# A change to a kernel

A Trainium2 kernel in raw Bass. Each change is traced through the code before it is run; then its result is given, and at the end why.

## The inputs

The reference program's inputs, by name, type and shape:

~~~text
L0_attn_x: float32 [4, 1024, 256]
L0_attn_W_theta: float32 [64, 256]
L0_attn_W_phi: float32 [64, 256]
L0_attn_W_g: float32 [256, 256]
L0_ffn_ln1_w: float32 [256]
L0_ffn_ln2_w: float32 [256]
L0_ffn_wqkv: float32 [384, 256]
L0_ffn_wo: float32 [256, 256]
L0_ffn_gate_w: float32 [8, 256]
L0_ffn_w13: float32 [8, 1024, 256]
L0_ffn_w2: float32 [8, 256, 512]
~~~

## The kernel

This version passes the check below. Parts that the changes do not touch are left out, as marked.

~~~python
import itertools
from collections import deque
from contextlib import ExitStack
import numpy as np
import concourse.bass as bass
from concourse import mybir
F32 = mybir.dt.float32
BF16 = mybir.dt.bfloat16
I32 = mybir.dt.int32
U32 = mybir.dt.uint32
ALU = mybir.AluOpType
ACT = mybir.ActivationFunctionType
AX = mybir.AxisListType
P = 128
NBATCH, SEQ, D = 4, 1024, 256
KD = D // P
TPB = SEQ // P
NTILE = NBATCH * TPB
LATENT = 64
NH, NKV, HD = 16, 4, 16
GRP = NH // NKV
QK = (NH + NKV) * HD
QKV = (NH + 2 * NKV) * HD
NE, TOPK, FFN = 8, 2, 512
KF = FFN // P
EPS = 1e-5
CH = 512
QR = SEQ // CH
TPR = CH // P
THETA = 10000.0
HK = NKV * HD // 2
KPARTS = (3, 2, 1)
STACK = sum(KPARTS) * HD
NMAX = 2
NPACK = 1 + GRP
MASKED = -1e38
NSTACK = 3
GROUPS = ((0,), (1,), (2,), (3,))
RW = D + 2
NOWHERE = 1 << 20
PAD_BLOCKS = 4
NBLK, NYOUT, NLABEL = 4, 3, 8
NSLOT, NGATED = 4, 4
LAST = len(GROUPS) - 1
HB = P // 2
def split_rows():
    blocks, left = [], [0]
    for gi, g in enumerate(GROUPS):
        n = left[-1] + TOPK * len(g) * SEQ
        blocks.append(-(-((n + NE * (HB - 1)) // HB) // 2) if gi == LAST else -(-(n - NE * (P - 1)) // P))
        left.append(n - blocks[-1] * P)
    return blocks, left[:-1]
NB, LEFT = split_rows()
NLEFT = max(LEFT) // P
assert all(n in (0, NLEFT * P) for n in LEFT)
MOST = 16
assert all(LEFT[gi] + len(g) * SEQ <= MOST * P for gi, g in enumerate(GROUPS))
STAGED = sum(NB[:2])
HALVES = (LEFT[LAST] + TOPK * len(GROUPS[LAST]) * SEQ + NE * (HB - 1)) // HB
SURE = -(-(LEFT[LAST] + TOPK * len(GROUPS[LAST]) * SEQ - NE * HB) // P)
NMIXED = NB[LAST] - SURE
NHALF = 2 * NMIXED
EARLIEST = sum(NB[:LAST]) - NMIXED + 2
WORK = [(gi, c) for gi in range(LAST) for c in range(NB[gi])] + [(LAST, c) for c in range(SURE)]
for i in range(NMIXED):
    WORK.insert(EARLIEST + 2 * i, (LAST, SURE + i))
MIXED_BLOCKS = range(EARLIEST, EARLIEST + 2 * NMIXED, 2)
HEAD_GROUPS = [(b, g) for b in range(NBATCH) for g in range(NKV)]
def max_units(r):
    if r:
        return [(jj, hh, 1, CH, (jj + 1) * P) for jj in range(TPR) for hh in range(GRP)]
    units = []
    for jj in range(TPR):
        w = (jj + 1) * P
        nh = GRP if jj < 2 else 2
        units += [(jj, h0, nh, w if jj < 2 else CH, w) for h0 in range(0, GRP, nh)]
    return units
def max_banks(r, u):
    return 1 if not r and max_units(r)[u][0] == 0 else 2
def heads_in(r, kt):
    n = min(GRP, CH // (CH - max(kt * P - r * CH, 0)))
    return n, range(0, GRP, n)
KEYS = ((0, 1, 2, 3), (4, 0, 5, 1, 6, 2, 7, 3))
ROOMY = (NBATCH - 1) * NKV * sum(map(len, KEYS))
def probs_of(m):
    return m % 3 if m < ROOMY else m % 2
def probs_before(m):
    return [n for n in range(max(m - 3, 0), m) if probs_of(n) == probs_of(m)][-1:]
def all_scored(b, g, r, kt):
    return ("score", b, g, r, kt, heads_in(r, kt)[1][-1])
RSQRT_STEPS = 11
NORM1_STEPS, NORM2_STEPS, NORM3_STEPS = RSQRT_STEPS + 2, RSQRT_STEPS + 5, RSQRT_STEPS + 1
HALF = TPB // 2
def gram_steps(b):
    return KD if b else TPB
PROJECT_DUE = ((-900, -800), (-2, 24), (8, 36), (20, 48))
def route_steps(gi):
    return 14, 3 + 1 + 3 + 2 * (gi > 0) + 4 + (12 if gi == LAST else 13) + 6 + 14 * (gi > 0), 3 + 7 * (gi == LAST)
def scatter_steps(gi):
    return new_rows(gi) + [("scatter", gi, TOPK, c) for c in range(NLEFT * (gi > 0))]
def new_rows(gi):
    return [("scatter", gi, s, c) for s in range(TOPK) for c in range(len(GROUPS[gi]) * TPB)]
LATENCY, COLD, FIRST_ROWS = 0.05, 0.1, 4.0
TURN, LIKE = 0.1, (2.0, 0.1)
DRAIN = {"PE": 0.15, "DVE": 0.08, "ACT": 0.11, "POOL": 0.04, "SP": 0.1}
LANDING = {"load_x": 7.0, "x1_store": 5.0, "x1_load": 6.0, "split_store": 3.2, "stack": 3.5, "maxT": 2.0, "pack": 3.0, "recip_store": 3.5, "spread": 8.0, "base_store": 4.0,
           "fill": 6.0, "carry": 7.0, "w13": 8.0, "w2": 8.0, "scatter": 4.5, "fetch": 5.0, "down": 3.5}
WORK_OF = {
    "weights": (("SP", 8.5),), "pair": (("PE", 1.9), ("ACT", 0.5)), "prepare": (("DVE", 2.0),),
    "load_x": (("SP", 1.0),), "stats": (("DVE", 0.33),), "aggr": (("DVE", 0.07),), "norm1": (("DVE", 0.08),), "xn": (("ACT", 0.49),),
    "xnT": (("PE", 0.44), ("ACT", 0.49)), "square": (("PE", 1.8), ("ACT", 0.49)), "x1": (("PE", 1.77), ("DVE", 0.61)),
    "stats2": (("DVE", 0.34),), "aggr2": (("DVE", 0.07),), "norm2": (("DVE", 0.08),), "h": (("ACT", 0.49),), "hT": (("PE", 0.44), ("ACT", 0.49)),
    "v": (("PE", 1.9), ("ACT", 0.55)), "gate_wo": (("PE", 0.5), ("ACT", 0.2)), "gate_h": (("DVE", 0.13),), "k_mm": (("PE", 1.75), ("DVE", 2.03)), "q1_mm": (("PE", 1.75),), "q2_mm": (("PE", 1.75), ("DVE", 2.4)),
    "split_store": (("SP", 0.6),), "stack": (("SP", 1.25),), "maxT": (("PE", 0.15), ("DVE", 0.52), ("SP", 1.2)),
    "mask": (("POOL", 0.6),), "pack": (("SP", 3.1),), "recip": (("DVE", 0.46),), "recip_store": (("SP", 0.6),), "spread": (("SP", 2.5),),
    "norm": (("POOL", 2.3),), "xhat": (("ACT", 0.49),), "wo": (("PE", 0.9), ("DVE", 0.35)), "square_sum": (("ACT", 0.41),), "base": (("POOL", 0.62),), "base_store": (("SP", 0.6),), "x1_store": (("SP", 1.2),), "x1_load": (("SP", 1.2),),
    "norm3": (("DVE", 0.08),), "h2": (("ACT", 0.4),), "fold": (("ACT", 1.04),),
    "gate": (("DVE", 0.13),), "route": (("DVE", 0.11),), "rank": (("PE", 0.2), ("DVE", 0.3)), "weight": (("DVE", 0.1),),
    "wexp": (("ACT", 0.11),), "scatter": (("POOL", 1.3),), "carry": (("SP", 0.6),), "ids": (("POOL", 0.4),), "fill": (("SP", 0.6),), "w13": (("SP", 0.6),), "w2": (("SP", 0.6),),
    "fetch": (("SP", 0.6),), "label": (("POOL", 0.2),), "blockT": (("PE", 0.23), ("DVE", 0.4)), "gatedT": (("PE", 0.44), ("ACT", 0.49)), "stage_even": (("ACT", 0.97),), "stage_odd": (("DVE", 0.68),), "down_even": (("ACT", 0.97),), "down_odd": (("DVE", 0.68),),
    "down": (("PE", 1.73), ("DVE", 0.4), ("POOL", 1.6))}
def work_of(step):
    stage, *at = step
    if stage == "gram":
        took = ("PE", 0.865 * TPB / gram_steps(at[0]))
        return (took, ("ACT", 0.49)) if at[1] == gram_steps(at[0]) - 1 else (took,)
    if stage == "split":
        b, c, u, i = at
        return ((("DVE", 0.6) if not b else ("POOL", 1.22), ("ACT", 0.53), ("POOL", 1.13), ("ACT", 0.53), ("DVE", 0.6) if not b else ("POOL", 1.13))[i],)
    if stage == "max":
        b, g, r, u = at
        jj, h0, nh, pitch, w = max_units(r)[u]
        columns = CH + w if r else nh * w
        return ("PE", (columns + P * nh * (not r)) / 2400 + 0.01), ("DVE", (0.17 if r else 0.07) + columns / 960)
    if stage in ("score", "pv"):
        b, g, r, kt = at[:4]
        w = CH - max(kt * P - r * CH, 0)
        if stage == "score":
            n = heads_in(r, kt)[0]
            return ("PE", n * w / 2400 + 0.01), ("ACT", 0.06 + n * w / 1200)
        last = kt == KEYS[r][-1]
        return (("PE", 0.03 + w / 600), ("ACT", 0.49)) if last else (("PE", 0.03 + w / 600),)
    if stage == "up":
        took = 1.72 if at[0] < STAGED else 1.87 if mixed(at[0]) else 1.82
        return (("PE", took), ("DVE", 0.6)) if at[1] else (("PE", took), ("ACT", 0.49), ("DVE", 0.6))
    if stage == "down" and mixed(at[0]):
        return ("PE", 1.85), ("DVE", 0.4), ("POOL", 1.6 if adds(at[0] + 1) - adds(at[0]) == 1 else 5.1)
    return WORK_OF[stage]
def mixed(w):
    return w in MIXED_BLOCKS
def mixed_before(w):
    return sum(v < w for v in MIXED_BLOCKS)
COPIES = [(w, i) for w in range(STAGED, len(WORK)) for i in range(2 if mixed(w) else 1)]
def copies_of(w):
    return [n for n, (v, _) in enumerate(COPIES) if v == w]
def adds(n):
    return n + mixed_before(n) - (mixed_before(n) == NMIXED and HALVES % 2)
ENGINES = ("PE", "DVE", "ACT", "POOL", "SP")
RING = 7
IN_RING = ("pair", "xnT", "gram", "square", "x1", "hT", "v", "k_mm", "q1_mm", "q2_mm", "max", "maxT", "score", "wo", "gate_wo", "rank",
           "blockT", "up", "gatedT", "down")
WARM, WINDOW, WARM_TOOK, WARM_FROM = 0.8, 3.4, 0.22, 5.0
SPACING = 3.5
AHEAD = {"DVE": 1.7, "ACT": 1.9}
def plan():
    orders, steps, place = {e: [] for e in ENGINES}, [], {}
# ... lines 167 to 172 left out
    NEVER = 1e9
    worked = deque()
    def chunk(b, g, r):
        return (b * NKV + g) * QR + r
    def chunk_at(m):
        return m // QR // NKV, m // QR % NKV, m % QR
    pvs = [("pv", b, g, r, kt) for b, g in HEAD_GROUPS for r in range(QR) for kt in KEYS[r]]
    pv_at = {step: m for m, step in enumerate(pvs)}
    def through(b, g):
        return [all_scored(b, g, QR - 1, last_kt[-1]), ("max", b, g, QR - 1, len(max_units(QR - 1)) - 1)]
    def gated_free(w):
        if w < STAGED:
            return [("gatedT", w - 2)] if w > 1 else [pvs[ROOMY - 1]]
        return [("down", w - NGATED)] if w - NGATED >= STAGED else [("gatedT", STAGED - 2)]
    def in_order(step):
        stage, b, i = step
        first = HALF // 2 if stage == "hT" else HALF
        return [(stage, b, i - 1)] if i == first else []
# ... lines 191 to 237 left out
        if stage in ("k_mm", "q1_mm", "q2_mm"):
# ... lines 239 to 307 left out
        if stage in ("rank", "wexp"):
# ... lines 309 to 341 left out
        if stage in ("stage_even", "stage_odd"):
# ... lines 343 to 345 left out
        if stage in ("down_even", "down_odd"):
# ... lines 347 to 352 left out
    FILLS = [("fill", i) for i in range(-(-NB[LAST] // PAD_BLOCKS))]
    def spread_over(first, last, steps):
        for i, step in enumerate(steps):
            yield first + (last - first) * i / max(len(steps) - 1, 1), step
    KTS = sum((r + 1) * TPR for r in range(QR))
    WHOLE = NKV * KTS
# ... lines 359 to 364 left out
        steps += [(2, ("gram", b, i)) for i in range(gram_steps(b))] + [(2, ("square", b, i)) for i in range(2)]
# ... lines 366 to 374 left out
    def close(b):
        steps = [("gate_h", b)] + [("xhat", b, j) for j in range(TPB)]
        for j in range(TPB):
            steps += [("wo", b, j), ("square_sum", b, j)]
        steps += [("norm3", b, i) for i in range(NORM3_STEPS)]
        return steps + [("gate", b)] + [("h2", b, j) for j in range(TPB)]
    def route(gi):
        hot = route_steps(gi)[0]
        return [("route", gi, i) for i in range(hot)] + [("wexp", gi), ("rank", gi)] + [("route", gi, i) for i in range(hot, sum(route_steps(gi)))]
    def sent(gi):
        steps = []
        for step in scatter_steps(gi):
            steps += [("weight", gi, step[2])] * (step[3] == 0 and step[2] < TOPK) + [step]
        return steps
    def scores():
        for n, (b, g) in enumerate(HEAD_GROUPS):
            at = n * KTS
            for r in range(QR):
                for kt in KEYS[r]:
                    for hh in heads_in(r, kt)[1]:
                        yield at, ("score", b, g, r, kt, hh)
                    at += 1
    def masks():
        for b, g in HEAD_GROUPS:
            for r in range(QR):
                for kt in [kt for kt in KEYS[r] if kt >= r * TPR]:
                    yield pv_at["pv", b, g, r, kt], ("mask", b, g, r, kt)
    def maxima():
        for n, (b, g) in enumerate(HEAD_GROUPS):
            steps = [s for r in range(QR) for s in [("max", b, g, r, u) for u in range(len(max_units(r)))] + [("maxT", b, g, r)]]
            first = len(max_units(0)) + 1 if n == 0 else 0
            yield from spread_over(-KTS, -KTS + 2, steps[:first])
            yield from spread_over((n - 1) * KTS + KTS * (n == 0), (n - 1) * KTS + 10, steps[first:])
    def stacks():
        for n, (b, g) in enumerate(HEAD_GROUPS):
            yield from spread_over((n - 1) * KTS - 6, (n - 1) * KTS, [("stack", b, g, c, qp) for c in range(QR) for qp in range(len(KPARTS))])
    def experts():
        n, steps = len(WORK), [("blockT", 0)]
        for w in range(n + 1):
            steps += [("up", w, 0)] * (w < n) + [("gatedT", w - 1)] * (0 < w <= STAGED or mixed(w - 1)) + [("blockT", w + 1)] * (w + 1 < n)
            steps += [("up", w, 1)] * (w < n) + [("down", w - 1)] * (w > 0)
        return [(LATER + i, s) for i, s in enumerate(steps)]
    LATER = 1e5
    END = NBATCH * WHOLE
# ... lines 419 to 431 left out
    for stage in ("recip", "recip_store", "spread", "norm"):
        streams.append((iter([((b * KD + k + 1) * 2 * KTS + 3, (stage, b, k)) for b in range(NBATCH) for k in range(KD)]), False))
    for gi, g in enumerate(GROUPS):
        at = (g[-1] + 1) * WHOLE
        streams += [(spread_over(at + 12, at + 60, route(gi)), False), (iter([(LATER + 100 * (gi == LAST) if step[0] == "scatter" else at + 30, step) for step in sent(gi)]), False)]
    for b in range(NBATCH):
# ... lines 438 to 442 left out
        for i in range(5):
            streams.append((spread_over(last - 8, last + 4, [("split", b, c, u, i) for c in range(QR) for u in range(3)]), False))
        streams.append((spread_over(last - 6, last + 6, [("split_store", b, c, u) for c in range(QR) for u in range(3)]), False))
        at = (b + 1) * WHOLE
        streams.append((spread_over(at, at + 12, close(b)), False))
        streams.append((spread_over(at, at + 8, [("base", b, j) for j in range(TPB)]), False))
    per_batch = {"load_x": 1, "x1_store": 1, "x1_load": 1, "stats": TPB, "aggr": TPB, "norm1": 2 * NORM1_STEPS, "xn": TPB, "xnT": TPB // 2, "gram": 0, "square": 2, "x1": TPB // 2,
                 "stats2": TPB, "aggr2": TPB, "norm2": 2 * NORM2_STEPS, "h": TPB, "hT": TPB // 2, "v": 2, "k_mm": QR, "q1_mm": QR, "q2_mm": QR,
                 "split": 15 * QR, "split_store": 3 * QR, "xhat": TPB, "wo": TPB, "base": TPB, "square_sum": TPB, "norm3": NORM3_STEPS, "h2": TPB,
                 "gate": 1, "gate_h": 1}
    streams, lazy = [s for s, _ in streams], [late for _, late in streams]
    def seat(step):
        n = max_banks(*step[3:]) if step[0] == "max" else KD if step[:2] == ("gram", 0) else 1
        at = min(range(RING - n + 1), key=lambda i: max(empty[i:i + n]))
        return at, n
    def ready_at(step):
        ready = 0.0
        for s in needs(step):
            if s not in done:
                return None
            ready = max(ready, done[s] + LATENCY)
        return ready
    def keep_warm(until):
        while True:
            at = clock["PE"]
            while worked and worked[0][1] < until - WINDOW:
                worked.popleft()
# ... lines 470 to 472 left out
            free = [i for i in range(RING) if empty[i] + LATENCY <= at]
            if not free:
                return
            step = ("warm", count.get("warm", 0))
            count["warm"] = step[1] + 1
            orders["PE"].append(step)
            steps.append(step)
            place[step] = free[0], 1
            clock["PE"] = at + WARM_TOOK
            worked.append((at, clock["PE"]))
    heads = [next(s, None) for s in streams]
    known = [None] * len(streams)
    progress, now, sent_at, quartered = -1000.0, 0.0, 0.0, False
    while any(heads) or any(q for e in ENGINES for q in pending[e].values()):
        best = None
        picks = {}
        for engine in ENGINES:
# ... lines 490 to 506 left out
                if step[0] == "gram" and count.get("gram", 0) < sum(gram_steps(b) for b in range(step[1])) or (
                        len(step) > 1 and count.get(step[0], 0) < per_batch.get(step[0], 0) * step[1]):
# ... lines 509 to 530 left out
        for engine, pick in picks.items():
            if best is None or pick[1] < best[1][1]:
                best = engine, pick
        engine, (_, start, n, due, step, i) = best
        chain = work_of(step)
# ... lines 536 to 545 left out
        orders[engine].append(step)
        in_ring = step[0] in IN_RING
        if i == 0:
            steps.append(step)
            count[step[0]] = count.get(step[0], 0) + 1
            heads[n], known[n] = next(streams[n], None), None
            if in_ring and not (step[0] == "gram" and step[2]):
                place[step] = seat(step)
                for k in range(place[step][0], sum(place[step])):
# ... lines 555 to 557 left out
        else:
            pending[engine][step[0]].pop(0)
            backlog[engine] -= chain[i][1]
        if i + 1 < len(chain):
            following = chain[i + 1][0]
            queue = pending[following].setdefault(step[0], [])
            queue.append((end + DRAIN[engine] + LATENCY, min(due, 0.0) if due >= LATER else due, step, i + 1))
            if step[0] == "up":
                queue.sort(key=lambda part: part[2])
            backlog[following] += chain[i + 1][1]
        else:
            done[step] = end + DRAIN[engine] + (FIRST_ROWS if step == ("load_x", 0) else LANDING.get(step[0], 0.0))
        if in_ring and engine in ("DVE", "ACT") and all(e not in ("DVE", "ACT") for e, _ in chain[i + 1:]):
            for s in [("gram", step[1], 0)] if step[0] == "gram" else [step, ("q1_mm", *step[1:])] if step[0] == "q2_mm" else [step]:
                for k in range(place[s][0], sum(place[s])):
                    empty[k] = end + DRAIN[engine]
    assert not any(heads)
    return orders, steps, place
class Queue:
    def __init__(self, engine, sem):
        self.engine, self.sem, self.passed = engine, sem, {}
    def wait_ge(self, name, n):
        if n > self.passed.get(name, 0):
            self.passed[name] = n
            self.engine.wait_ge(self.sem[name], n)
def slot(name, depth, m, parts=1):
    return f"{name}{m % depth}", 16 * parts * (m // depth + 1)
def mega_kernel(nc, x, wtheta, wphi, wgT, ln1, ln2, wqkvT, wo, woT, gateT, w13T, w2T,
                rope_q, rope_k, eye, tri, ids, out):
    with ExitStack() as ctx:
        orders, steps, place = plan()
        nth, last = {}, {}
        for step in steps:
            last[step[0]] = nth[step] = last.get(step[0], 0) + 1
        def sb(name, shape, dt=F32):
            return ctx.enter_context(nc.sbuf_tensor(name, shape, dt))[:]
        def carve(mem, sizes):
            at, views = 0, []
            for n in sizes:
                views.append(mem[:, at:at + n])
                at += n
            assert at <= mem.shape[1], (at, mem.shape)
            return views
        def grid(view, a):
            return view.rearrange("p (a b) -> p a b", a=a)
# ... lines 603 to 606 left out
        xn, xnT = [grid(v, TPB) for v in sets[0:2]], [grid(v, KD) for v in sets[2:4]]
        h, hT = xn, xnT
        gram, gw, mix = grid(gram_f, KD), grid(gw_f, KD), grid(mix_f, KD)
# ... lines 610 to 640 left out
        ident = sb("ident", [P, P])
# ... lines 642 to 644 left out
        before = sb("before", [P, P], BF16)
# ... lines 646 to 676 left out
        def gated_of(w):
            return gated[w % 2] if w < STAGED else (gated + gatedT)[w % NGATED]
# ... lines 679 to 693 left out
        def masked(w):
            n = (CH + w) // 2
            return bass.AP(masking.tensor, masking.offset + CH - (n - P) - P, [masking.ap[0], [P, 2], [1, n]])
        def hot(gi):
            return routing[gi][4].bitcast(BF16)[:, 0:len(GROUPS[gi]) * TPB * NE]
        def places(gi):
            nt = len(GROUPS[gi]) * TPB
            wk, wts = routing[gi][6], routing[gi][5]
            return (wk[:, 0:nt], wk[:, nt:2 * nt], routing[gi][9][:, 0:NLEFT]), (wts[:, 0:nt], wts[:, nt:2 * nt])
        psum = ctx.enter_context(nc.psum_tensor("psum", [P, 8 * CH], F32))[:]
        bank = [psum[:, i * CH:(i + 1) * CH] for i in range(8)]
        pv_bank = bank[7]
        assert all(len(g) == 1 for g in GROUPS)
        emptied = {
            "pair": lambda s: ("pair_out", 1), "xnT": lambda s: ("xnT_out", nth[s]), "gram": lambda s: ("gram_out", s[1] + 1),
            "square": lambda s: ("square_out", nth[s]), "x1": lambda s: ("x1", nth[s]), "hT": lambda s: ("hT_out", nth[s]),
            "v": lambda s: ("v_out", 2 * nth[s]), "k_mm": lambda s: ("rope", 7 * nth[s] - 4), "q1_mm": lambda s: ("rope", 7 * nth[s]),
            "q2_mm": lambda s: ("rope", 7 * nth[s]), "max": lambda s: ("max", nth[s]), "maxT": lambda s: ("neg", 2 * nth[s]),
            "score": lambda s: ("exp", nth[s]), "wo": lambda s: ("x2", nth[s]), "gate_wo": lambda s: ("gate_wo", KD),
            "rank": lambda s: ("rank_out", 2 * nth[s]), "blockT": lambda s: ("blockT_out", nth[s]),
            "up": lambda s: ("gated", nth[s]), "gatedT": lambda s: ("gatedT_out", nth[s]), "down": lambda s: ("y", nth[s])}
        turn, free = {}, {}
        for step in steps:
            if step in place:
                at, n = place[step]
                turn[step] = psum[:, at * CH:(at + n) * CH], [free[i] for i in range(at, at + n) if i in free]
                if step[0] != "warm":
                    for i in range(at, at + n):
                        free[i] = emptied[step[0]](step)
        def gram_parts(b):
            return grid(turn["gram", b, 0][0], KD)[:, :, 0:D]
        recips = nc.dram_tensor("recips", [NBATCH * KD, 2 * QR, GRP, CH], F32, kind="Internal").ap()
        parts = [nc.dram_tensor(f"qk_parts{b}", [3, QR, QK, CH], BF16, kind="Internal").ap() for b in range(NBATCH)]
        rows = [nc.dram_tensor(f"routed{i}", [n * P + (LEFT + [0])[i + 1], RW], F32, kind="Internal").ap() for i, n in enumerate(NB)]
# ... lines 728 to 731 left out
        def kview(w):
            return w.rearrange("(k p) n -> p k n", p=P)
        def q_rows(b, qp, c):
            return parts[b][qp, c, 0:NH * HD, :].rearrange("(i g h) t -> g i (h t)", g=NKV, h=GRP)
# ... lines 736 to 747 left out
        sem = {n: ctx.enter_context(nc.semaphore(n)) for n in names}
        def buffer_loaded(q, b, g, r):
            n = b * NKV + g
            for c in range(r + 1):
                q.wait_ge(f"stack{n % NSTACK}_{c}", 16 * 2 * len(KPARTS) * (n // NSTACK + 1))
        def stack_read(q, b, g):
            q.wait_ge("score_mm", nth[all_scored(b, g, QR - 1, KEYS[-1][-1])])
            q.wait_ge("max_mm", nth["max", b, g, QR - 1, len(max_units(QR - 1)) - 1])
        def attention_done(q):
            q.wait_ge("pv_mm", last["pv"])
            stack_read(q, *HEAD_GROUPS[-1])
        def landed(q, name, depth, n):
            for m in range(max(n - depth, 0), n):
                q.wait_ge(*slot(name, depth, m))
        def split_unit(b, c, u):
            return (b * QR + c) * 3 + u
        def chunk(b, g, r):
            return (b * NKV + g) * QR + r
        def scatters(gi):
            return sum(len(scatter_steps(i)) for i in range(gi + 1))
        def rows_sent(gi):
            return scatters(gi - 1) + len(new_rows(gi))
        def routed(gi, part):
            n = sum(sum(route_steps(i)) for i in range(gi))
            first, second, third = route_steps(gi)
            return n + {"hot": first, "places": first + second, "all": first + second + third}[part]
        block = ctx.enter_context(nc.Block())
        @block.sync
        def _(e):
            q = Queue(e, sem)
            def load_x(b):
                for i in range(2):
                    half = slice(i * TPB // 2, (i + 1) * TPB // 2)
                    q.wait_ge(f"x_half{i}", 16 * b)
                    if b > 1:
                        q.wait_ge("x1_store", 32 * (b - 1))
                        q.wait_ge("h", TPB * (b - 1))
                    e.dma_start(x1[b % 2][:, half], x_v[b][:, half]).then_inc(sem[f"x_half{i}"], 16)
            load_x(0)
            e.dma_start(ident, eye).then_inc(sem["load_eye"], 16)
            e.dma_start(wt_f, wtheta).then_inc(sem["load_latent"], 16)
            e.dma_start(wp_f, wphi).then_inc(sem["load_latent"], 16)
# ... lines 790 to 800 left out
            def projected():
                q.wait_ge("square_mm", last["square"])
                q.wait_ge("v_mm", last["v"])
                q.wait_ge("q2_mm", last["q2_mm"])
                q.wait_ge("split_lo", last["k_mm"] * 3)
                q.wait_ge("rope", 7 * last["k_mm"])
                landed(q, "split_store", 4, last["k_mm"] * 3)
                q.wait_ge("x1_store", 32 * NBATCH)
            for step in orders["SP"]:
# ... lines 810 to 833 left out
                elif stage == "stack":
# ... lines 835 to 838 left out
                    if n >= NSTACK:
                        stack_read(q, *HEAD_GROUPS[n - NSTACK])
                    e.dma_start(s[to:to + nk * HD, c, GRP, :], parts[b][0:nk, c, NH * HD + g:QK:NKV, :].rearrange("s i t -> i s t")).then_inc(landing, 16)
                    e.dma_start(s[to:to + nk * HD, c, 0:GRP, :].rearrange("p h t -> p (h t)"),
                                q_rows(b, qp, c)[g].unsqueeze(1).broadcast_to([HD, nk, GRP * CH])).then_inc(landing, 16)
# ... lines 844 to 888 left out
                elif stage == "fill":
# ... lines 890 to 893 left out
                    q.wait_ge("set", 2)
                    e.dma_start(to, pad.unsqueeze(1).broadcast_to([P, to.shape[1], RW])).then_inc(sem[f"pad_store{m % 2}"], 16)
                elif stage == "carry":
                    gi, = at
# ... lines 898 to 928 left out
            def setting():
                nonlocal made
                q.wait_ge("set", made)
                made += 1
# ... lines 933 to 1045 left out
        def _(e):
            q = Queue(e, sem)
            for step in orders["ACT"]:
                stage, *at = step
                if stage == "pair":
                    q.wait_ge("pair_mm", 1)
                    e.activation(pairT, grid(turn[step][0], KD), ACT.Copy, scale=float(D) ** -0.5).then_inc(sem["pair_out"], 1)
                elif stage == "xn":
                    b, j = at
# ... lines 1055 to 1058 left out
                    o = b % 2
                    e.activation(xn[o][:, j], x1[o][:, j], ACT.Identity, bias=rt[:, o, 4, j:j + 1], scale=rt[:, o, 0, j:j + 1]).then_inc(sem["xn"], 1)
                elif stage == "h":
                    b, j = at
                    o = b % 2
                    q.wait_ge("norm2", NORM2_STEPS * (2 * b + j // HALF + 1))
                    q.wait_ge("gram_mm", nth["gram", b, gram_steps(b) - 1])
                    q.wait_ge("xnT_mm", TPB // 2 * (b + 1))
                    e.activation(h[o][:, j], x1[o][:, j], ACT.Identity, bias=shifts[:, b, 1, j:j + 1], scale=scales[:, b, 1, j:j + 1]).then_inc(sem["h"], 1)
# ... lines 1068 to 1075 left out
                elif stage == "h2":
# ... lines 1077 to 1079 left out
                    q.wait_ge("base", nth[step])
                    e.activation(hr, hr, ACT.Copy, scale=rstd2[:, j:j + 1]).then_inc(sem["h2"], 1)
                elif stage == "fold":
                    k, ex = at
                    w = w13_s[:, k, ex * 2 * FFN:(ex + 1) * 2 * FFN]
                    q.wait_ge(*slot("w13_load", 4, nth[step] - 1))
                    q.wait_ge("load_ln2", 16)
                    e.activation(w, w, ACT.Copy, scale=ln2_s[:, k:k + 1]).then_inc(sem["w13"], 1)
                elif stage == "square_sum":
                    b, j = at
                    q.wait_ge("x2", nth[step])
                    q.wait_ge("norm3", NORM3_STEPS * (b - 1) + 1)
                    e.activation(attnT.bitcast(BF16)[:, 0, j * D:(j + 1) * D], hrow[:, j, 0:D], ACT.Square, accum_out=sumsq[:, j:j + 1]).then_inc(sem["square_sum"], 1)
                elif stage == "xnT":
                    b, c = at
                    q.wait_ge("xnT_mm", nth[step])
                    if b > 1:
                        q.wait_ge("v_mm", 2 * (b - 1))
                        q.wait_ge("q2_mm", QR * (b - 1))
                    e.activation(xnT[b % 2][:, :, 2 * c * P:(2 * c + 2) * P], grid(turn[step][0], KD), ACT.Copy).then_inc(sem["xnT_out"], 1)
                elif stage == "gram" and at[1] == gram_steps(at[0]) - 1:
                    q.wait_ge("gram_mm", nth[step])
                    e.activation(gram, gram_parts(at[0]), ACT.Copy).then_inc(sem["gram_out"], 1)
                elif stage == "square":
                    q.wait_ge("square_mm", nth[step])
                    e.activation((gw, mix)[at[1]], grid(turn[step][0], KD), ACT.Copy).then_inc(sem["square_out"], 1)
                elif stage == "hT":
                    b, c = at
                    q.wait_ge("hT_mm", nth[step])
                    q.wait_ge("x1_mm", TPB // 2 * (b + 1))
                    e.activation(hT[b % 2][:, :, 2 * c * P:(2 * c + 2) * P], grid(turn[step][0], KD), ACT.Copy).then_inc(sem["hT_out"], 1)
                elif stage == "v":
                    b, c = at
                    tiles = slice(c * HALF, (c + 1) * HALF)
                    got = turn[step][0][:, 0:HALF * (NKV * HD + NE)].rearrange("p (t c) -> p t c", t=HALF)
                    q.wait_ge("v_mm", nth[step])
                    q.wait_ge("set", 3)
                    e.activation(v1[:, b, tiles, :, 0:HD], got[:, :, 0:NKV * HD].rearrange("p t (g c) -> p t g c", g=NKV), ACT.Copy).then_inc(sem["v_out"], 1)
                    e.activation(early[:, b, tiles], got[:, :, NKV * HD:], ACT.Copy).then_inc(sem["v_out"], 1)
                elif stage == "gate_wo":
                    q.wait_ge("gate_wo_mm", 1)
                    q.wait_ge("load_wo", 32)
                    for k in range(KD):
                        e.activation(wo_s[:, k, 0:NE], turn[step][0][:, k * NE:(k + 1) * NE], ACT.Copy).then_inc(sem["gate_wo"], 1)
                elif stage == "split" and at[3] in (1, 3):
                    b, c, u, i = at
                    m, n = split_unit(b, c, u), (2 * HK, P, P)[u]
                    if i == 1:
                        q.wait_ge("split_sum", m + 1)
                        q.wait_ge(*slot("split_store", 4, m - 2))
                        e.activation(splits[m % 2][0:n, 0], qk32[m % 2][0:n], ACT.Copy).then_inc(sem["split_hi"], 1)
                    else:
                        q.wait_ge("split_res", m + 1)
                        e.activation(splits[m % 2][0:n, 1], qres[m % 2][0:n], ACT.Copy).then_inc(sem["split_mid"], 1)
                elif stage == "score":
                    b, g, r, kt, hh = at
# ... lines 1136 to 1140 left out
                elif stage == "pv":
                    b, g, r, kt = at
                    if kt == KEYS[r][-1]:
                        m = chunk(b, g, r)
                        q.wait_ge("pv_mm", nth[step])
                        q.wait_ge(*slot("pack", 2, m - 2, NPACK))
                        e.activation(heads_out[m % 2], pv_bank, ACT.Copy).then_inc(sem["pv_out"], 1)
                elif stage == "wexp":
                    gi, = at
# ... lines 1150 to 1163 left out
                elif stage == "gatedT":
# ... lines 1165 to 1169 left out
                    q.wait_ge("pv_mm", ROOMY)
                    e.activation(gatedT[w % 2] if w < STAGED else mixedT[mixed_before(w) % 2], turn[step][0], ACT.Copy).then_inc(sem["gatedT_out"], 1)
                elif stage == "stage_even":
                    n, = at
                    w, i = COPIES[n]
                    gi, c = WORK[w]
                    q.wait_ge("w13", KD * NE)
                    q.wait_ge("route", routed(gi, "all"))
                    attention_done(q)
                    if n >= NSLOT:
                        q.wait_ge("up_mm", 2 * (COPIES[n - NSLOT][0] + 1))
                    of = bexp_half[0:1, 2 * mixed_before(w) + i:2 * mixed_before(w) + i + 1] if mixed(w) else bexp[gi][0:1, c:c + 1]
                    at_w = e.value_load(of, min_val=0, max_val=(NE - 1) * 2 * FFN)
                    e.activation(slots[n % NSLOT][:, 0], w13_s[:, 0, bass.ds(at_w, 2 * FFN)], ACT.Copy).then_inc(sem["stage_even"], 1)
                elif stage == "down_even":
                    w, = at
                    q.wait_ge("route", routed(LAST, "all"))
                    attention_done(q)
                    q.wait_ge("square_sum", NTILE)
# ... lines 1189 to 1191 left out
                    at_w = e.value_load(bexp_half[0:1, 2 * mixed_before(w) + 0:2 * mixed_before(w) + 1], min_val=0, max_val=(NE - 1) * 2 * FFN)
                    e.activation(w2_slots[2 * (mixed_before(w) % 2) + 0], w2_mem[:, bass.ds(at_w, KF * D)], ACT.Copy).then_inc(sem["down_even"], 1)
        @block.vector
        def _(e):
            q = Queue(e, sem)
            made = {}
            def in_chain(name):
                q.wait_ge(name, made.get(name, 0))
                made[name] = made.get(name, 0) + 1
# ... lines 1201 to 1218 left out
            def norm1(b):
                q.wait_ge("xn", TPB * (b - 1))
                for half in range(2):
                    s, m = (v[:, b % 2][:, :, half * HALF:(half + 1) * HALF] for v in (rt, mv.rearrange("p s t c -> p s c t")))
                    q.wait_ge("aggr", TPB * b + HALF * (half + 1))
                    in_chain("norm1")
                    e.tensor_scalar(s[:, 1], m[:, 1], EPS, None, ALU.add).then_inc(sem["norm1"], 1)
                    yield
                    yield from rsqrt("norm1", s[:, 0], s[:, 1], s[:, 2], s[:, 3])
                    in_chain("norm1")
                    e.scalar_tensor_tensor(s[:, 4], m[:, 0], -1.0, s[:, 0], ALU.mult, ALU.mult).then_inc(sem["norm1"], 1)
                    yield
            def norm2(b):
                q.wait_ge("xn", TPB * (b + 1))
                for half in range(2):
                    s, m, scale, shift = (v[:, :, half * HALF:(half + 1) * HALF] for v in (
# ... lines 1235 to 1253 left out
            def norm3(b):
                q.wait_ge("square_sum", TPB * (b + 1))
                q.wait_ge("h2", TPB * b)
                t = rt[:, 2]
                in_chain("norm3")
                e.tensor_scalar(t[:, 1], sumsq, 1.0 / D, EPS, ALU.mult, ALU.add).then_inc(sem["norm3"], 1)
                yield
                yield from rsqrt("norm3", rstd2, t[:, 1], t[:, 2], t[:, 3])
# ... lines 1262 to 1274 left out
                def by_expert(v):
                    return v.unsqueeze(1).broadcast_to([P, nt, NE])
                def by_row(v):
                    return v.unsqueeze(2).broadcast_to([P, nt, NE])
# ... lines 1279 to 1439 left out
                    def of_left(v):
                        return v.unsqueeze(1).broadcast_to([P, NLEFT, NE])
# ... lines 1442 to 1524 left out
            def go_on(make, *key):
                if (make, key) not in chains:
                    chains[make, key] = make(*key)
                next(chains[make, key])
            for step in orders["DVE"]:
                stage, *at = step
                if stage == "prepare":
                    q.wait_ge("load_eye", 16)
                    e.tensor_copy(identb, ident).then_inc(sem["const"], 1)
                    q.wait_ge("load_tri", 16)
                    e.tensor_scalar(causal, tri_in[:, 0:P], MASKED, None, ALU.mult).then_inc(sem["const"], 1)
# ... lines 1536 to 1558 left out
                elif stage == "x1":
                    b, i = at
                    to = x1[b % 2][:, 2 * i:2 * i + 2]
                    q.wait_ge("x1_mm", nth[step])
                    q.wait_ge("xn", TPB * (b + 1))
                    e.tensor_tensor(to, grid(turn[step][0], 2), to, ALU.add).then_inc(sem["x1"], 1)
                elif stage == "stats2":
                    b, j = at
# ... lines 1567 to 1569 left out
                elif stage == "aggr2":
                    b, j = at
                    q.wait_ge("stats2", nth["stats2", b, j])
                    q.wait_ge("xn", TPB * (b + 1))
                    e.bn_aggr(mv[:, b % 2, j], st[:, b % 2, j]).then_inc(sem["aggr2"], 1)
                elif stage == "norm2":
# ... lines 1576 to 1610 left out
                elif stage == "max":
# ... lines 1612 to 1618 left out
                    if r:
                        q.wait_ge("const", 6)
                        keys = grid(turn[step][0][:, 0:CH + w], 2)
                        e.tensor_tensor_reduce(keys, keys, masked(w), 1.0, -3e38, ALU.add, ALU.max, to).then_inc(sem["max"], 1)
                    else:
                        e.tensor_reduce(to, took, AX.X, ALU.max).then_inc(sem["max"], 1)
                elif stage == "maxT":
                    b, g, r = at
# ... lines 1627 to 1701 left out
                elif stage == "stage_odd":
# ... lines 1703 to 1705 left out
                    q.wait_ge("w13", KD * NE)
                    q.wait_ge("route", routed(gi, "all"))
                    attention_done(q)
                    if n >= NSLOT:
# ... lines 1710 to 1713 left out
                elif stage == "down_odd":
                    w, = at
                    q.wait_ge("route", routed(LAST, "all"))
                    attention_done(q)
                    q.wait_ge("square_sum", NTILE)
# ... lines 1719 to 1724 left out
        def _(e):
            q = Queue(e, sem)
            offset = {}
            for step in orders["PE"]:
# ... lines 1729 to 1733 left out
                if stage == "warm":
                    q.wait_ge("load_eye", 16)
                    e.matmul(bk[:, 0:P], ident, ident, start=True, stop=True)
                elif stage == "pair":
                    q.wait_ge("load_latent", 32)
                    for k in range(KD):
                        m = e.matmul(bk[:, k * D:(k + 1) * D], wp_f[:, k * P:(k + 1) * P], wt_f, start=True, stop=True)
                    m.then_inc(sem["pair_mm"], 1)
                elif stage == "xnT":
                    b, c = at
                    q.wait_ge("load_eye", 16)
                    q.wait_ge("xn", nth["xn", b, 2 * c + 1])
                    for i in range(4):
                        j, k = 2 * c + i % 2, i // 2
                        m = e.transpose(bk[:, i * P:(i + 1) * P], xn[b % 2][:, j, k * P:(k + 1) * P], ident)
                    m.then_inc(sem["xnT_mm"], 1)
                elif stage == "gram":
                    b, i = at
                    to = gram_parts(b)
                    q.wait_ge("xn", TPB * (b + 1) if b else i + 1)
                    for j, k in [(j, i) for j in range(TPB)] if b else [(i, k) for k in range(KD)]:
                        m = e.matmul(to[:, k], xn[b % 2][:, j, k * P:(k + 1) * P], xn[b % 2][:, j], start=(j == 0), stop=(j == TPB - 1))
                    m.then_inc(sem["gram_mm"], 1)
                elif stage == "square":
                    b, second = at
                    lhs, rhs = (pairT, gw) if second else (gram, wgT_s)
                    if second:
                        q.wait_ge("square_out", nth[step] - 1)
                        q.wait_ge("pair_out", 1)
                    else:
                        q.wait_ge("gram_out", b + 1)
                        q.wait_ge("load_wg", 16)
                    for r in range(KD):
                        for k in range(KD):
                            m = e.matmul(bk[:, r * D:(r + 1) * D], lhs[:, k, r * P:(r + 1) * P], rhs[:, k], start=(k == 0), stop=(k == KD - 1))
                    m.then_inc(sem["square_mm"], 1)
                elif stage == "x1":
                    b, i = at
                    q.wait_ge("square_out", KD * (b + 1))
                    q.wait_ge("xnT_out", TPB // 2 * (b + 1))
                    for c in range(2):
                        j = 2 * i + c
                        for k in range(KD):
                            m = e.matmul(bk[:, c * D:(c + 1) * D], xnT[b % 2][:, k, j * P:(j + 1) * P], mix[:, k], start=(k == 0), stop=(k == KD - 1))
                    m.then_inc(sem["x1_mm"], 1)
                elif stage == "hT":
                    b, c = at
                    q.wait_ge("h", nth["h", b, 2 * c + 1])
                    for i in range(4):
                        j, k = 2 * c + i % 2, i // 2
                        m = e.transpose(bk[:, i * P:(i + 1) * P], h[b % 2][:, j, k * P:(k + 1) * P], ident)
                    m.then_inc(sem["hT_mm"], 1)
                elif stage == "v":
# ... lines 1787 to 1832 left out
                elif stage == "maxT":
                    b, g, r = at
                    q.wait_ge("max", nth["max", b, g, r, len(max_units(r)) - 1])
                    e.transpose(bk[0:16, 0:P], mx[:, r], ident).then_inc(sem["maxT_mm"], 1)
                elif stage == "score":
                    b, g, r, kt, hh = at
# ... lines 1839 to 1878 left out
                elif stage == "up":
# ... lines 1880 to 1882 left out
                    if half == 0:
                        q.wait_ge("route", routed(gi, "all"))
                        q.wait_ge("w13", KD * NE)
                    if half == 0 and not mixed(w):
# ... lines 1887 to 1911 left out
                elif stage == "down":
                    w, = at
                    q.wait_ge(*(("gated", 2 * (w + 1)) if w >= STAGED and not mixed(w) else ("gatedT_out", nth["gatedT", w])))
                    rowsT = gatedT[w % 2] if w < STAGED else mixedT[mixed_before(w) % 2] if mixed(w) else gated_of(w)
                    for i in range(4):
# ... lines 1917 to 1927 left out
def rope_tables():
    inv_freq = (np.float32(1.0) / np.power(np.float32(THETA), np.arange(0, HD, 2, dtype=np.float32) / np.float32(HD))).astype(np.float32)
    freqs = (np.arange(SEQ, dtype=np.float32)[:, None] * inv_freq[None, :]).T
    cos, sin = np.cos(freqs), np.sin(freqs)
    q = np.stack([np.repeat(a, NH, axis=0) for a in (cos, sin)])
    k = np.stack([np.repeat(np.concatenate(a), NKV, axis=0) for a in ((cos, cos), (-sin, sin))])
    return np.ascontiguousarray(q), np.ascontiguousarray(k)
def kernel(L0_attn_x, L0_attn_W_theta, L0_attn_W_phi, L0_attn_W_g, L0_ffn_ln1_w, L0_ffn_ln2_w,
# ... lines 1936 to 1938 left out
    def lay(a):
        return np.ascontiguousarray(np.asarray(a))
# ... lines 1941 to 1955 left out
    args = [nc.dram_tensor(k, v.shape, mybir.dt.from_np(v.dtype), kind="ExternalInput").ap() for k, v in ins.items()]
    out = nc.dram_tensor("out_0", [NBATCH, SEQ, D], F32, kind="ExternalOutput").ap()
# ... lines 1958 to 1961 left out
~~~

## The check

Each version is built for the chip and then run in the instruction-level simulator with its race detector on. The run must end, and the outputs must be finite and agree with the reference within bounds. A version can fail by a data race, a semaphore race, a deadlock, NaN or inf, wrong values, a read of memory that it has not written, or a refusal by the build. The simulator fills memory that was never written with NaN and refuses most reads of bytes that still belong to an earlier tile. The race detector takes semaphore waits and drains, with what follows from them, as order. Queue order serves between TensorE's matmuls and transposes, except in the row-tile case below; on another engine it does not order a compute instruction's write after an earlier compute instruction's read, whatever the distance. It also counts as data races, when nothing orders them, two engines on one PSUM bank and 32-partition quadrant, reads included; two matmuls from different row tiles of one tiling mode into one bank and quadrant; and two Pool instructions in which different Q7 cores both read or both write the same 16 partitions, the cores being counted from each operand's start partition. A wait on an engine's compute instruction covers its earlier compute instructions. Most reads of SBUF or PSUM bytes last written under another tensor's name are refused, padding included.

## Change 1, to the kernel above

~~~diff
--- before.py
+++ after.py
@@ -122,8 +122,9 @@
 def work_of(step):
     stage, *at = step
     if stage == "gram":
-        took = ("PE", 0.865 * TPB / gram_steps(at[0]))
-        return (took, ("ACT", 0.49)) if at[1] == gram_steps(at[0]) - 1 else (took,)
+        if at[0]:
+            return ("PE", 1.85 if at[1] else 3.46), ("ACT", 0.29)
+        return (("PE", 0.865), ("ACT", 0.49)) if at[1] == TPB - 1 else (("PE", 0.865),)
     if stage == "split":
         b, c, u, i = at
         return ((("DVE", 0.6) if not b else ("POOL", 1.22), ("ACT", 0.53), ("POOL", 1.13), ("ACT", 0.53), ("DVE", 0.6) if not b else ("POOL", 1.13))[i],)
@@ -452,7 +453,7 @@
                  "gate": 1, "gate_h": 1}
     streams, lazy = [s for s, _ in streams], [late for _, late in streams]
     def seat(step):
-        n = max_banks(*step[3:]) if step[0] == "max" else KD if step[:2] == ("gram", 0) else 1
+        n = max_banks(*step[3:]) if step[0] == "max" else KD if step[0] == "gram" else 1
         at = min(range(RING - n + 1), key=lambda i: max(empty[i:i + n]))
         return at, n
     def ready_at(step):
@@ -567,7 +568,7 @@
             backlog[following] += chain[i + 1][1]
         else:
             done[step] = end + DRAIN[engine] + (FIRST_ROWS if step == ("load_x", 0) else LANDING.get(step[0], 0.0))
-        if in_ring and engine in ("DVE", "ACT") and all(e not in ("DVE", "ACT") for e, _ in chain[i + 1:]):
+        if in_ring and not (step[0] == "gram" and not step[2]) and engine in ("DVE", "ACT") and all(e not in ("DVE", "ACT") for e, _ in chain[i + 1:]):
             for s in [("gram", step[1], 0)] if step[0] == "gram" else [step, ("q1_mm", *step[1:])] if step[0] == "q2_mm" else [step]:
                 for k in range(place[s][0], sum(place[s])):
                     empty[k] = end + DRAIN[engine]
@@ -705,7 +706,7 @@
         pv_bank = bank[7]
         assert all(len(g) == 1 for g in GROUPS)
         emptied = {
-            "pair": lambda s: ("pair_out", 1), "xnT": lambda s: ("xnT_out", nth[s]), "gram": lambda s: ("gram_out", s[1] + 1),
+            "pair": lambda s: ("pair_out", 1), "xnT": lambda s: ("xnT_out", nth[s]), "gram": lambda s: ("gram_out", 2 * s[1] + 1),
             "square": lambda s: ("square_out", nth[s]), "x1": lambda s: ("x1", nth[s]), "hT": lambda s: ("hT_out", nth[s]),
             "v": lambda s: ("v_out", 2 * nth[s]), "k_mm": lambda s: ("rope", 7 * nth[s] - 4), "q1_mm": lambda s: ("rope", 7 * nth[s]),
             "q2_mm": lambda s: ("rope", 7 * nth[s]), "max": lambda s: ("max", nth[s]), "maxT": lambda s: ("neg", 2 * nth[s]),
@@ -1097,9 +1098,13 @@
                         q.wait_ge("v_mm", 2 * (b - 1))
                         q.wait_ge("q2_mm", QR * (b - 1))
                     e.activation(xnT[b % 2][:, :, 2 * c * P:(2 * c + 2) * P], grid(turn[step][0], KD), ACT.Copy).then_inc(sem["xnT_out"], 1)
-                elif stage == "gram" and at[1] == gram_steps(at[0]) - 1:
+                elif stage == "gram":
+                    b, i = at
                     q.wait_ge("gram_mm", nth[step])
-                    e.activation(gram, gram_parts(at[0]), ACT.Copy).then_inc(sem["gram_out"], 1)
+                    if b:
+                        e.activation(gram[:, i], gram_parts(b)[:, i], ACT.Copy).then_inc(sem["gram_out"], 1)
+                    else:
+                        e.activation(gram, gram_parts(b), ACT.Copy).then_inc(sem["gram_out"], 1)
                 elif stage == "square":
                     q.wait_ge("square_mm", nth[step])
                     e.activation((gw, mix)[at[1]], grid(turn[step][0], KD), ACT.Copy).then_inc(sem["square_out"], 1)
@@ -1752,7 +1757,11 @@
                     to = gram_parts(b)
                     q.wait_ge("xn", TPB * (b + 1) if b else i + 1)
                     for j, k in [(j, i) for j in range(TPB)] if b else [(i, k) for k in range(KD)]:
-                        m = e.matmul(to[:, k], xn[b % 2][:, j, k * P:(k + 1) * P], xn[b % 2][:, j], start=(j == 0), stop=(j == TPB - 1))
+                        own = i * P if b else 0
+                        m = e.matmul(to[:, k, own:], xn[b % 2][:, j, k * P:(k + 1) * P], xn[b % 2][:, j, own:], start=(j == 0), stop=(j == TPB - 1))
+                    if b and i:
+                        q.wait_ge("gram_out", 2 * b)
+                        m = e.transpose(to[:, 1, 0:P], gram[:, 0, P:], ident)
                     m.then_inc(sem["gram_mm"], 1)
                 elif stage == "square":
                     b, second = at
@@ -1761,7 +1770,7 @@
                         q.wait_ge("square_out", nth[step] - 1)
                         q.wait_ge("pair_out", 1)
                     else:
-                        q.wait_ge("gram_out", b + 1)
+                        q.wait_ge("gram_out", 2 * b + 1)
                         q.wait_ge("load_wg", 16)
                     for r in range(KD):
                         for k in range(KD):
~~~

### Trace

1. The hunks in order.
 - `work_of`: for b>0, each gram step becomes a PE part (3.46 for i=0, 1.85 for i=1) plus an ACT part; b=0 keeps 8 PE steps with ACT on the last.
 - `seat`: every gram step that gets seated takes KD=2 ring banks.
 - Planner release: `empty` is not set by a gram step with index 0.
 - `emptied`: the gram threshold becomes `gram_out >= 2*b+1`.
 - ACT: one copy per gram step for b>0, into `gram[:, i]`; b=0 copies everything at once.
 - PE: for b>0 matmuls write columns `own:`, and i=1 adds a wait on `gram_out` and a transpose.
 - `square`: the wait becomes `2*b+1`.

2. Count of `gram_out`. Batch 0 increments once if the ACT order holds only one gram entry for b=0. `orders[engine].append(step)` appends only for chain parts on that engine; for b=0 only i=TPB-1=7 has an ACT part. The ACT branch is now `stage == "gram"` without an index test, and only (0,7), (b,0), (b,1) reach it. Values: after b=0: 1; after (1,0): 2; (1,1): 3; (2,0): 4; (2,1): 5; (3,1): 7. The end of batch b is 2b+1, matching `emptied` and `square`. The transpose of batch b waits for 2b: b=1 waits 2, which is (1,0)'s copy; b=3 waits 6, (3,0)'s copy. The counts match, provided ACT runs the grams in order; the pending queue for a stage is popped from the front, and only `up` is sorted, so order follows PE order.

3. Count of `gram_mm`. One increment per step: `nth` is 8 at b=0's end, then 9, 10, 11, and so on. ACT for (1,0) waits `gram_mm >= 9`; (1,1) waits 10. The last instruction carries the increment; for (1,1) that is the transpose. The `h` wait uses `nth["gram", b, gram_steps(b)-1]`, still the last step.

4. Banks. `gram_parts(b)` is `grid(turn["gram", b, 0][0], KD)[:, :, 0:D]`. `grid` splits the turn's columns by 2. Before the change, b>0 had n=1: 512 columns split into 256 and 256, one bank. Now n=2: 1024 columns split into two of 512, each cut to 256. So `to[:, 0]` is in bank s and `to[:, 1]` in bank s+1. While ACT copies `to[:, 0]` from bank s, PE runs (b,1) matmuls in bank s+1. Different banks raise no collision.

5. Does the later use of the seated banks wait for release? `place[step] = seat(step)` is applied only when `not (gram and step[2])`, so place holds (b,0) only. `turn[("gram",b,0)]` is banks at..at+2 and the free list for both. `free[i] = ("gram_out", 2b+1)` for both banks, which covers both ACT copies. The PE's wait on the turn's free list is in the left-out start of the PE loop; for (b,1), which has no turn entry, it must already skip, since b=0 steps 1–7 and b>0's old step 1 have none either.

6. Planner `empty`. At seating, some left-out lines presumably mark `empty` for occupied banks; the release loop runs with `chain[i+1:]` holding no DVE or ACT. For (b,0), whose chain now ends on ACT, the added clause `not (step[0] == "gram" and not step[2])` prevents an early release. For (b,1), step[2]=1, it releases `place[("gram", b, 0)]`. For b=0, only i=7 has an ACT part and step[2]=7, so it releases. Does `seat` find two adjacent banks at b>0? `max` already seats two, so the lookup exists; the range is `RING-2+1`=6 positions. Whether the PE pick checks the seat for a gram with index above 0 is in left-out lines, whose treatment of b=0's later steps is the precedent.

7. Planner dependency. Does (b,1) need (b,0) done? PE would issue (b,1) after (b,0) in any case, as the stream is sequential. If ACT's copy of (b,0) is ordered late in ACT, PE stalls at the `gram_out` wait. Could that be a cycle? ACT order is built by simulated time; the copy of (b,0) lies in ACT's order at some position, perhaps behind an ACT entry that needs PE work after (b,1). `needs` for gram is left out, and its old form might give no edge from (b,1) to (b,0). The planner's clock for (b,1) does not then wait on the (b,0) ACT part: PE's (b,1) could be scheduled at once after (b,0), 1.85 long. For a deadlock, ACT must place an entry X before the (b,0) copy, X depending on PE's work after (b,1). The copy becomes pending at (b,0) end + 0.2. (b,1) ends at the earliest 1.85 later. An X dependent on a PE step after (b,1) becomes ready later than that by more than 1.85. ACT picks among ready parts by start and due; a ready copy could be overtaken by scores whose due is earlier. The due of a pending part is that of its step, and the pick rule is left out. The `AHEAD` backlog limit of ACT 1.9 bounds how long ACT queues run. A copy that lost to more urgent scores for over 2 µs while PE produced those scores could close a cycle.

8. Testing that further. The line `queue.append((end + DRAIN[engine] + LATENCY, min(due, 0.0) if due >= LATER else due, step, i + 1))` gives readiness and due. Scores continue; those issued on PE after (b,1) become ACT-ready past the copy. For X ahead of the copy, ACT must prefer X. With PE time between and AHEAD at 1.9, the copy, older, is likely earlier. The left-out lines after `ENGINES` picking and in `needs` (lines 191 to 237) may also hold an edge; gram is not printed there. No cycle is shown by printed lines.

9. Values for b>0. `own = i*P`. Step 0: own=0, `to[:, 0, 0:]` 256 columns, lhsT `xn[:, j, 0:P]`, rhs full 256, j=0..7: row block 0 of the Gram matrix. Step 1: own=128, `to[:, 1, 128:256]`, lhsT columns 128:256, rhs columns 128:256. That is G11. The remaining G10 = G01 transposed. `gram[:, 0, P:]` is G01 (partition is the row in block 0, columns 128..255). The transpose gives [128,128] with G01.T = G10 into `to[:, 1, 0:P]`. Right. b=0: own=0, full columns. Symmetry holds because each G entry is a sum of products xn·xn; the rounding is the same or nearly so.

10. PSUM accumulation. G11's group ends with `stop` at j=7 before the transpose, in the same bank s+1. The transpose clears the bank's bits but not the data, and nothing accumulates there afterwards. G11 stays readable. The reverse order would also matter little. The matmul group for columns 128:256 opens with start at j=0, and nothing else is open in that bank.

11. Dtype. `gram` appears in `square` as lhs against `wgT_s`, and `ident` is F32, as is xn, which is transposed with `ident`. `gram_f` is carved; its dtype is in left-out lines, but `grid(gram_f, KD)` gives `gram[:, 0, P:]` of 128 columns. `sb` defaults to F32 and `gram` pairs with F32 operands in matmuls such as `pairT` and `gw`. A PE transpose of fp32 writes fp32 PSUM, as PSUM tiles here are.

12. WAR on `gram` in SBUF. ACT's (b,0) copy writes `gram[:, 0]` after `gram_mm >= nth[(b,0)]`. Earlier readers: square(b-1,0) on PE, and now the transpose of (b-1,1). Both are earlier on PE than gram (b,0)'s final matmul if the plan orders square(b-1,0) before gram(b,0). Under the stream order within batch, `(2, ("gram", b, i))` then `square`, and per-batch counts require `square` of earlier batches only for squares. Waiting `gram_mm` covers earlier PE instructions. Before the change, the copy came at the end of (b,1); now it comes after (b,0), so square(b-1,0) must precede (b,0), not merely (b,1). x1 of batch b-1, which needs both square steps of that batch, is due before gram b. ACT write of `gram[:, 1]` follows (b,1)'s transpose, which reads only `gram[:, 0]`.

13. PE race on partial read: square(b,0) waits `gram_out >= 2b+1`, so both halves are there. Also `gram_f` may share memory with other names through `carve`, but the region and its last users are in left-out lines; the write of `gram[:, 0]` starts one gram step (about 2 µs) earlier. Its sharers would need order by PE position; not visible.

14. Weighing. Counts, banks, values and releases agree. The riskiest new access is the transpose reading `gram[:, 0, P:]`, closed by `q.wait_ge("gram_out", 2 * b)`. The residual is a plan-order deadlock, the PE stalling on an ACT copy queued behind work that needs the stalled PE; the printed lines do not show one. The forecast is a pass, with deadlock as the remaining risk.

Verdict before the run: it passes the check (chance of passing: 77 in 100).

### Result

The version passed the check. It also gave the right result on a Trainium2 chip.

## Why change 1 passed

A near version failed with a data race:

~~~text
PsumBankConflict: PSUM bank conflict (core 0): Activation READ(psum) and the earlier PE WRITE(psum) both use PSUM bank 4, partitions 0-31, and nothing orders them: the earlier instruction is PE instruction #162 and engine Activation is only synchronized with PE instructions through #152.
Prior Instruction I-10460 :  PE Matmult out=[dt.float32@psum_set+2432:[[4096, 128], [1, 128]]] in=[dt.float32@w13_mem_set+3456:[[16384, 128], [1, 128]], dt.float32@w13_mem_set+3456:[[16384, 128], [1, 128]]] start_tensor_calc=False stop_tensor_calc=False tile_size=(128, 128) tile_position=(0, 0) 
[cut]
~~~

From that version to this one:

~~~diff
--- before.py
+++ after.py
@@ -454,5 +454,5 @@
     streams, lazy = [s for s, _ in streams], [late for _, late in streams]
     def seat(step):
-        n = max_banks(*step[3:]) if step[0] == "max" else KD if step[:2] == ("gram", 0) else 1
+        n = max_banks(*step[3:]) if step[0] == "max" else KD if step[0] == "gram" else 1
         at = min(range(RING - n + 1), key=lambda i: max(empty[i:i + n]))
         return at, n
~~~

The easiest break is that ACT now copies half a Gram matrix while PE builds the other half. For b > 0, `gram[:, i]` is copied after each step, and the (b,0) copy waits only for that step's `gram_mm`. PE goes straight on to the (b,1) matmuls, and its `gram_out` wait comes only before the transpose.

What keeps the halves apart is `KD if step[0] == "gram" else 1` in `seat`. The turn is 1024 columns, so `gram_parts` puts `to[:, 0]` and `to[:, 1]` in adjacent banks.

In the near version a later batch's turn is one bank, and both halves lie in it. Its message names the PE write at psum+2432. Bank 4 starts at 2048, and 2432 is 384 columns in, which is 256 + 128: `to[:, 1, own:]` with `own` 128. The ACT read is likely the `gram[:, 0]` copy, synchronized only through PE #152 while the write is #162.

The rule is in the check and in the Trainium skill's PSUM page: two engines on one bank and quadrant need order, even at different columns. The kernel before the change shared one bank safely, because its single copy waited for the last gram step.

The trace in hindsight. Step 4 decided it: 1024 columns split into two banks, so the (b,0) copy and the (b,1) matmuls never share one. Step 5 adds the release of both banks at `2*b+1`.

Step 11 is false where it says "`gram` pairs with F32 operands in matmuls such as `pairT` and `gw`". The line `(pairT, gw) if second else (gram, wgT_s)` pairs `gram` only with `wgT_s`, not with `pairT` or `gw`.

Step 14 names the transpose's read as riskiest; the near version failed at the bank split of step 4 instead. Steps 5, 6, 7, 8, 11, 12 and 13 leaned on left-out lines or on the plan's likely order. The pass settles the deadlock doubt of steps 7 and 8 and the sharing doubts of steps 12 and 13 for this plan.

To carry over. When one PSUM evacuation is split so that an engine copies one part while TensorE still writes another, work out each part's bank from the turn's width. Parts that share a 32-partition quadrant need separate banks or a wait, even at disjoint columns.
